# A change to a kernel

A Trainium2 kernel in raw Bass. Each change is traced through the code before it is run; then its result is given, and at the end why.

## The inputs

The reference program's inputs, by name, type and shape:

~~~text
L0_attn_x: float32 [8, 512, 256]
L0_attn_w_down_q: float32 [128, 256]
L0_attn_w_down_kv: float32 [128, 256]
L0_attn_w_up_q: float32 [1024, 128]
L0_attn_w_up_k: float32 [1024, 128]
L0_attn_w_up_v: float32 [1024, 128]
L0_attn_w_out: float32 [256, 1024]
L0_attn_ln_scale: float32 [256]
L0_attn_ln_bias: float32 [256]
L0_ffn_w1: float32 [1024, 256]
L0_ffn_b1: float32 [1024]
L0_ffn_w2: float32 [256, 1024]
L0_ffn_b2: float32 [256]
L1_attn_Wq: float32 [256, 256]
L1_attn_Wk: float32 [256, 256]
L1_attn_Wv: float32 [256, 256]
L1_attn_Wo: float32 [256, 256]
L1_ffn_Wg: float32 [256, 8]
L1_ffn_bg: float32 [8]
L1_ffn_W1: float32 [8, 256, 1024]
L1_ffn_b1: float32 [8, 1024]
L1_ffn_W2: float32 [8, 1024, 256]
L1_ffn_b2: float32 [8, 256]
~~~

## The kernel

This version passes the check below. Parts that the changes do not touch are left out, as marked.

~~~python
from contextlib import ExitStack
import numpy as np
import concourse.bass as bass
from concourse import mybir
F32 = mybir.dt.float32
F32R = mybir.dt.float32r
ALU = mybir.AluOpType
ACT = mybir.ActivationFunctionType
AX = mybir.AxisListType
P = 128
B, S, D = 8, 512, 256
T = B * S
NT = S // P
KC = D // P
H0, DH = 16, 64
NP = H0 // 2
FF = 1024
# ... lines 18 to 22 left out
TB = TILE // P
MAX_TRIPS = T // TILE
CAP = T + TILE
DW = D + 16
# ... lines 27 to 34 left out
PE, DVE, ACTE, POOL = range(WORKERS)
# ... lines 36 to 41 left out
    def sb(self, name, shape, dt=F32):
        return self.ctx.enter_context(self.nc.sbuf_tensor(f"{self.name}_{name}", shape, dt))
# ... lines 44 to 47 left out
    def sem(self, name):
        s = self.lasting(name)
        self.cleared.append(s)
        return s
# ... lines 52 to 66 left out
def layer_norm(nc, dve, x, out, stats, mean_var, var_eps, std, rstd, shift, ready, done, root_done):
    sem, n = done
# ... lines 69 to 75 left out
    nc.vector.tensor_scalar(var_eps, mean_var[:, :, 1], EPS, None, ALU.add).then_inc(sem, 1)
# ... lines 77 to 79 left out
    nc.vector.scalar_tensor_tensor(out=shift, in0=mean_var[:, :, 0], scalar=-1.0, in1=rstd,
                                   op0=ALU.mult, op1=ALU.mult).then_inc(sem, 1)
    dve.wait_ge(sem, n + 2 * tiles + 3)
    for t in range(tiles):
        nc.vector.tensor_scalar(out[:, t, :], x[:, t, :], rstd[:, t:t + 1], shift[:, t:t + 1],
                                ALU.mult, ALU.add).then_inc(sem, 1)
# ... lines 86 to 92 left out
def stage_f(nc, x, w1_rows, w1_t, w2_t, b1, b2, wd_t, ln_sb, ident_d, part, latents):
    with ExitStack() as ctx:
        st = Stage(nc, ctx, "f")
        sb, bank = st.sb, st.bank
        spent = []
        def sem(name):
            spent.append(st.lasting(name))
            return spent[-1]
# ... lines 101 to 114 left out
        x_t = [sb(f"x_t{i}", [P, NT, D]) for i in range(2)]
# ... lines 116 to 144 left out
        pT = [bank(f"pT{c}") for c in range(KC)]
# ... lines 146 to 203 left out
        with nc.Block() as block:
            @block.sync
            def _(sp):
                half = FF // 2
                rows = w1_rows.rearrange("(m p) d -> p m d", p=P)
                turned = w1_t.rearrange("(c p) f -> p c f", p=P)
                sp.dma_start(x_t[0][:], tokens(x, 0)).then_inc(x_in[0], 16)
                sp.dma_start(ident[:], ident_d).then_inc(ident_in, 16)
                sp.dma_start(w1s[:, :, 0:half], turned[:, :, 0:half]).then_inc(w1s_in[0], 16)
# ... lines 213 to 216 left out
                sp.dma_start(w1s[:, :, half:], turned[:, :, half:]).then_inc(w1s_in[1], 16)
                sp.dma_start(w1r[:, MC // 2:, :], rows[:, MC // 2:, :]).then_inc(w1r_in[1], 16)
                sp.dma_start(x_t[1][:], tokens(x, 1)).then_inc(x_in[1], 16)
# ... lines 220 to 222 left out
                def load(b):
                    sp.wait_ge(sum_done, b - 1)
                    sp.dma_start(x_t[b % 2][:], tokens(x, b)).then_inc(x_in[b % 2], 16)
# ... lines 226 to 230 left out
                for b in range(B + 2):
# ... lines 232 to 237 left out
                    if b < B:
                        sp.wait_ge(c_lo_done, 2 * b + 2)
                        sp.dma_start(latent(latents, b), c_parts[b % 2][:].bitcast(F32)).then_inc(latents_out[b % 2], 16)
                    if b == 2:
                        sp.wait_ge(latents_out[0], 16)
                        sp.dma_start(latent(latents, B), latent(latents, 0)).then_inc(spare_done, 16)
# ... lines 244 to 249 left out
            def _(pool):
                def spread_base(b):
# ... lines 252 to 256 left out
                    for t in range(NT):
                        nc.gpsimd.tensor_scalar(diag[:, t, :], ident[:], rstd2[:, 1, t:t + 1], None,
                                                ALU.mult).then_inc(diag_done, 1)
# ... lines 260 to 262 left out
                    nc.gpsimd.tensor_tensor(base[b % RB][:], x_t[b % 2][:], xn[b % 2][:],
                                            ALU.add).then_inc(sum_done, 1)
# ... lines 265 to 267 left out
                    nc.gpsimd.tensor_tensor(base[b % RB][:], base[b % RB][:], b2_rows[:],
                                            ALU.add).then_inc(base_done, 1)
                def result(q):
# ... lines 271 to 275 left out
                    nc.gpsimd.tensor_tensor(out[q % RO][:], y[q % 2][:], base[b % RB][:, 2 * i:2 * i + 2, :],
                                            ALU.add).then_inc(out_done, 1)
# ... lines 278 to 280 left out
                for c in range(KC):
                    span = slice(2 * c * P, 2 * (c + 1) * P)
                    nc.gpsimd.tensor_scalar(wd_s[:, span], wd[:, span], ln[:, 0, c:c + 1], None,
                                            ALU.mult).then_inc(wd_scaled, 1)
# ... lines 285 to 298 left out
            def _(act):
# ... lines 300 to 302 left out
                def x_high(b):
                    for c in range(KC):
                        act.wait_ge(xT_done, KC * b + c + 1)
                        nc.scalar.copy(xT_hi[b % 2][:, c, :], pT[c][:]).then_inc(xT_hi_done, 1)
                def columns(b):
                    act.wait_ge(spread_done, b + 1)
                    nc.scalar.copy(cols[b % 2][:], pT[0][:]).then_inc(cols_done, 1)
# ... lines 310 to 360 left out
            def _(dve):
                def moments(b):
                    dve.wait_ge(x_in[b % 2], 16 * (b // 2 + 1))
                    for t in range(NT):
                        nc.vector.bn_stats(stats[:, t, :], x_t[b % 2][:, t, :]).then_inc(norm, 1)
# ... lines 366 to 369 left out
                    nc.vector.tensor_scalar(var2[:, 0, :], mean_var[:, :, 1], EPS, None, ALU.add).then_inc(norm, 1)
# ... lines 371 to 373 left out
                    nc.vector.tensor_tensor(share[:], mean_var[:, :, 1], inv_var[:], ALU.mult).then_inc(norm, 1)
                    dve.wait_ge(norm, normed(b, SHARE))
                    nc.vector.tensor_scalar(var2[:, 1, :], share[:], EPS, None, ALU.add).then_inc(norm, 1)
                def normalise(b):
                    dve.wait_ge(root, b + 1)
                    if b:
                        dve.wait_ge(diag_done, NT * b)
                    nc.vector.reciprocal(rstd2[:], std2[:]).then_inc(norm, 1)
                    dve.wait_ge(norm, normed(b, ROOTS))
                    nc.vector.scalar_tensor_tensor(out=shift[:], in0=mean_var[:, :, 0], scalar=-1.0,
                                                   in1=rstd2[:, 0, :], op0=ALU.mult, op1=ALU.mult).then_inc(norm, 1)
                    dve.wait_ge(norm, normed(b, SHIFT))
                    if b >= 2:
                        dve.wait_ge(sum_done, b - 1)
                    for t in range(NT):
                        nc.vector.tensor_scalar(xn[b % 2][:, t, :], x_t[b % 2][:, t, :], rstd2[:, 0, t:t + 1],
                                                shift[:, t:t + 1], ALU.mult, ALU.add).then_inc(norm, 1)
                def x_low(b):
                    for c in range(KC):
                        dve.wait_ge(xT_hi_done, KC * b + c + 1)
                        nc.vector.tensor_tensor(xT_lo[b % 2][:, c, :], pT[c][:], xT_hi[b % 2][:, c, :],
                                                ALU.subtract).then_inc(xT_lo_done, 1)
                def means(h):
                    dve.wait_ge(w1r_in[h], 16)
                    span = slice(h * MC // 2, (h + 1) * MC // 2)
                    nc.vector.tensor_reduce(alpha1[:, span], w1r[:, span, :], AX.X, ALU.add,
                                            apply_absolute_value=True).then_inc(alpha1_done, 1)
                    dve.wait_ge(alpha1_done, 2 * h + 1)
                    nc.vector.tensor_scalar(alpha1[:, span], alpha1[:, span], 1.0 / D, None,
                                            ALU.mult).then_inc(alpha1_done, 1)
                def scale(b, i):
# ... lines 405 to 408 left out
                    nc.vector.tensor_tensor(scaled[i][:], pC[:], cols[b % 2][:], ALU.mult).then_inc(scaled_done, 1)
                def latent_low(b, i):
                    dve.wait_ge(c_hi_done, 2 * b + i + 1)
                    nc.vector.scalar_tensor_tensor(out=c_parts[b % 2][:, 2 + i, :], in0=scaled[i][:],
                                                   scalar=c_bias[:, i:i + 1], in1=c_parts[b % 2][:, i, :],
                                                   op0=ALU.add, op1=ALU.subtract).then_inc(c_lo_done, 1)
                def weigh(q):
# ... lines 416 to 418 left out
                    nc.vector.tensor_tensor(y[q % 2][:], pY[q % 2][:], alpha2[:], ALU.mult).then_inc(y_done, 1)
                moments(0)
                normalise(0)
# ... lines 422 to 425 left out
                for b in range(B):
                    for m in range(MC):
# ... lines 428 to 438 left out
                        if b + 1 < B and m == 1:
                            normalise(b + 1)
# ... lines 441 to 454 left out
                    if not b:
                        dve.wait_ge(sums_done, 1)
                        for i in range(2):
                            nc.vector.tensor_scalar(alpha2[:, i, :], pY[0][:, 0, :], 1.0 / FF, None,
                                                    ALU.mult).then_inc(alpha2_done, 1)
# ... lines 460 to 466 left out
            def _(pe):
                def transposes(b):
# ... lines 469 to 471 left out
                    for c in range(KC):
                        for t in range(NT):
                            last = nc.tensor.transpose(pT[c][:, t * P:(t + 1) * P],
                                                       xn[b % 2][:, t, c * P:(c + 1) * P], ident[:])
                        last.then_inc(xT_done, 1)
                def spread(b):
                    pe.wait_ge(diag_done, NT * (b + 1))
                    pe.wait_ge(xT_lo_done, KC * b + 1)
                    for t in range(NT):
                        last = nc.tensor.matmul(pT[0][:, t * P:(t + 1) * P], ones[:], diag[:, t, :],
                                                start=True, stop=True)
                    last.then_inc(spread_done, 1)
# ... lines 484 to 504 left out
                def down(b, m):
                    t, half = m // 2, m % 2
                    q = 2 * b + t // 2
                    if t == 0:
                        pe.wait_ge(g_lo_done, MC * b + (half + 1) * MC // 2)
                    if not t % 2 and not half and q >= 2:
                        pe.wait_ge(y_done, q - 1)
                    last = halves(b, t, half)
                    if t % 2 and half:
# ... lines 514 to 517 left out
                for b in range(B):
                    pe.wait_ge(xT_lo_done, KC * (b + 1))
                    for m in range(MC):
# ... lines 521 to 528 left out
                        if not b and m == 0:
# ... lines 530 to 537 left out
                            spread(0)
# ... lines 539 to 544 left out
                        if b + 1 < B and m == 6:
                            spread(b + 1)
# ... lines 547 to 551 left out
                        last.then_inc(sums_done, 1)
                        pe.wait_ge(sign2_done, 1)
                        pe.wait_ge(alpha2_done, 2)
                for m in range(MC):
                    down(B - 1, m)
                pe.wait_ge(down_done, 2 * B)
    return spent
# ... lines 559 to 565 stand in the diff
        ident = sb("ident", [P, P])
        neg_blocks = sb("neg_blocks", [P, NT, P])
        ones = sb("ones", [P, P], F32R)
        row_of = sb("row_of", [P, GROUP, DH])
        wo = sb("wo", [P, NP * D])
        cos = sb("cos", [P, S])
        sin = sb("sin", [P, S])
        names = {"q": (wq_t, WQK), "k": (wk_t, WQK), "v": (wv_t, H0 * DH)}
        w_hi = {n: sb(f"w{n}_hi", [P, f], F32R) for n, (_, f) in names.items()}
# ... lines 575 to 584 stand in the diff
        spare_done = sem("spare_done")
        latents_in = sem("latents_in")
        round_done = [sem(f"round_done{i}") for i in range(2)]
        round_read = [sem(f"round_read{i}") for i in range(2)]
        cos_done = sem("cos_done")
        swapped_in = sem("swapped_in")
        rope_done = sem("rope_done")
# ... lines 592 to 598 left out
        inv_done = sem("inv_done")
        inv_out = sem("inv_out")
        inv_in = sem("inv_in")
        att_out = sem("att_out")
        norm_done = sem("norm_done")
        v_out = sem("v_out")
        part_in = sem("part_in")
        stored = sem("stored")
        raw = {n: sb(f"raw_{n}", [P, f]) for n, (_, f) in names.items()}
        x_t = sb("x_t", [P, NT, D])
# ... lines 609 to 619 left out
        inv = sb("inv", [P, S])
        inv_by_head = sb("inv_by_head", [P, GROUP, S])
        RA = 14
        att = sb("att", [P, RA, S])
        pT = st.bank("pT", (P, 2, S))
        pA = st.bank("pA")
        pD = st.bank("pD")
        pG = [st.bank(f"pG{i}", (P, 2, S)) for i in range(2)]
        rounds = {}
        def number(*what):
            rounds[what] = len(rounds)
        def out_at(u, t):
            b, p = divmod(u, NP)
            return (b - 1, 2 * (p - 3) + t - 1) if b >= 1 and p in (3, 4) and t in (1, 2) else None
        def values_at(u, t):
            b, p = divmod(u, NP)
            if p == 1 and t in (1, 2):
                return b, 1, t - 1
            if p == NP - 1 and t in (1, 2) and b + 1 < B:
                return b + 1, 0, t - 1
            return None
        for u in (0, 1):
            number("qk", u)
        for i in range(2):
            number("values", 0, 0, i)
        for t in range(NT):
            number("max", 0, t)
        number("neg", 0)
        for u in range(UNITS):
            for t in range(NT):
                if t == 0 and u + 2 < UNITS:
                    number("qk", u + 2)
                if u + 1 < UNITS:
                    number("max", u + 1, t)
                if out_at(u, t):
                    number("out", *out_at(u, t))
                if values_at(u, t):
# ... lines 657 to 664 stand in the diff
            return pG[n % 2], round_read[n % 2]
        def wait_read(eng, *what):
            n = rounds[what]
            eng.wait_ge(round_read[n % 2], n // 2 + 1)
        with nc.Block() as block:
            @block.sync
            def _(sp):
                def latents_for(b):
                    if b >= 1:
                        wait_filled(sp, "qk", NP * b - 1)
                    sp.dma_start(c[:].bitcast(F32), latent(latents, b)).then_inc(latents_in, 16)
                def part_for(b):
                    if b >= 1:
# ... lines 678 to 684 stand in the diff
                    if u >= 1:
                        sp.wait_ge(rope_done, u)
                    for i in range(4):
                        to, frm = slice(32 * i, 32 * i + 32), slice(32 * (i ^ 1), 32 * (i ^ 1) + 32)
                        sp.dma_start(swapped[to, :, :], by_sin[frm, :, :]).then_inc(swapped_in, 16)
                def spread(g):
                    sp.wait_ge(inv_done, 2 * g + 2)
                    for h in range(2):
                        sp.dma_start(inverses[g % 2, h, :, :], inv[64 * h:64 * h + GROUP, :]).then_inc(inv_out, 16)
                    sp.wait_ge(inv_out, 32 * (g + 1))
                    if g >= 1:
                        sp.wait_ge(norm_done, 2 * g)
                    for h in range(2):
                        sp.dma_start(inv_by_head[64 * h:64 * h + 64, :, :],
                                     inverses[g % 2, h, :, :].unsqueeze(0).to_broadcast([64, GROUP, S])).then_inc(inv_in, 16)
# ... lines 700 to 704 left out
                for dst, src in ((sin, rope_s), (cos, rope_c)):
                    sp.dma_start(dst[:], src).then_inc(tables_in, 16)
                raw_for("v")
                for dst, src in ((ident, ident_d), (neg_blocks, neg_blocks_d)):
                    sp.dma_start(dst[:], src).then_inc(masks_in, 16)
                swap(0)
# ... lines 711 to 716 stand in the diff
                        swap(u + 2)
                    if u % GROUP == 0 and u >= GROUP:
                        spread(u // GROUP - 1)
                    if b >= 1 and p == 6:
                        store(b - 1)
                        part_for(b)
                    if p == NP - 3 and b + 1 < B:
                        latents_for(b + 1)
# ... lines 725 to 731 stand in the diff
            @block.tensor
            def _(pe):
                def begin(*what):
                    n = rounds[what]
                    if n >= 2:
                        pe.wait_ge(round_read[n % 2], n // 2)
                    return pG[n % 2], round_done[n % 2]
                def queries_and_keys(u):
                    b, p = divmod(u, NP)
# ... lines 741 to 747 left out
                def values(b, half, i):
                    pair, done = begin("values", b, half, i)
                    pe.wait_ge(latents_in, 16 * (b + 1))
                    cols = slice(half * 512, half * 512 + 512)
# ... lines 752 to 769 left out
                def shifted(u, t):
# ... lines 771 to 777 left out
                    for i, (k, q) in enumerate(((lo, hi), (hi, lo), (hi, hi))):
                        for h in range(2):
                            rows = slice(64 * h, 64 * h + 64)
                            nc.tensor.matmul(pT[:, h, :], k[rows, 1, ks], q[rows, 0, :], start=(i == 0), stop=False)
                    if t == 0:
                        wait_read(pe, "neg", u)
                    for h in range(2):
                        rows = slice(64 * h, 64 * h + 64)
                        last = nc.tensor.matmul(pT[:, h, :], ones[rows, :], neg_max[rows, u % 2, :, :],
                                                start=False, stop=True)
                    last.then_inc(st_done, 1)
                def weigh(u, t):
                    n = NT * u + t
                    b, p = divmod(u, NP)
                    if t == 0:
                        pe.wait_ge(v_out, 4 * (2 * b + p // 4 + 1))
                        if u >= 1:
                            pe.wait_ge(att_out, u)
                    pe.wait_ge(exp_done, n + 1)
                    for h in range(2):
                        last = nc.tensor.matmul(pA[64 * h:64 * h + 64, :], v[:, t, p, h, :], pr[:, n % RP, h, :],
                                                start=(t == 0), stop=(t == NT - 1))
                    last.then_inc(pv_done, 1)
                def collect_sums(u):
                    pe.wait_ge(summed, 3 * u + 3)
                    if u % GROUP == 0 and u >= GROUP:
                        pe.wait_ge(inv_done, 2 * (u // GROUP))
                    for h in range(2):
                        last = nc.tensor.matmul(pD[64 * h:64 * h + 64, :], row_of[:, u % GROUP, :], total[:, u % 2, h, :],
                                                start=(u % GROUP == 0), stop=(u % GROUP == GROUP - 1))
                    last.then_inc(den_done, 1)
                def project_out(b, t):
                    pair, done = begin("out", b, t)
                    if not b and not t:
                        pe.wait_ge(wo_in, 16)
                    pe.wait_ge(norm_done, NP // 2 * (b + 1))
                    ts = slice(t * P, (t + 1) * P)
                    for p in range(NP):
# ... lines 816 to 821 stand in the diff
                pe.wait_ge(w_lo_done, 3)
                for i in range(2):
                    values(0, 0, i)
                for t in range(NT):
                    scores(0, t)
                pe.wait_ge(masks_in, 32)
                transpose_maxima(0)
                pe.wait_ge(fills, 3 + GROUP)
                for u in range(UNITS):
                    for t in range(NT):
                        if t == NT - 1 and u + 1 < UNITS:
# ... lines 833 to 838 left out
                        if t == 0 and u + 2 < UNITS:
# ... lines 840 to 842 left out
                        if t < NT - 1 and u + 1 < UNITS:
                            scores(u + 1, t)
                        if out_at(u, t):
                            project_out(*out_at(u, t))
                        if values_at(u, t):
                            values(*values_at(u, t))
                    if u + 1 < UNITS:
# ... lines 850 to 857 stand in the diff
                    pair, read = wait_filled(dve, "qk", u)
                    if u >= 1:
                        dve.wait_ge(swapped_in, 64 * u)
                    if u >= 2:
                        dve.wait_ge(qk_lo_done, u - 1)
                    nc.vector.tensor_tensor(by_sin[:], pair[:], sin[:].unsqueeze(1).to_broadcast([P, 2, S]), ALU.mult)
                    nc.vector.tensor_tensor(by_cos[:, u % 2, :, :], pair[:], cos[:].unsqueeze(1).to_broadcast([P, 2, S]),
                                            ALU.mult).then_inc(read, 1)
# ... lines 866 to 868 left out
                def negate(u):
# ... lines 870 to 872 left out
                    nc.vector.tensor_tensor(neg_max[:, u % 2, :, :], pair[:, 0, 0:P].unsqueeze(1).to_broadcast([P, NT, P]),
                                            neg_blocks[:], ALU.mult).then_inc(read, 1)
                def invert(g, half):
                    cols = slice(half * S // 2, (half + 1) * S // 2)
                    dve.wait_ge(den_done, GROUP * (g + 1))
                    if g >= 1:
                        dve.wait_ge(inv_out, 32 * g)
                    nc.vector.reciprocal(inv[:, cols], pD[:, cols]).then_inc(inv_done, 1)
                def normalise(k):
                    dve.wait_ge(inv_in, 32 * (2 * k // GROUP + 1))
                    dve.wait_ge(att_out, 2 * k + 2)
                    two = slice(2 * k % RA, 2 * k % RA + 2)
                    nc.vector.tensor_tensor(att[:, two, :], att[:, two, :],
                                            inv_by_head[:, 2 * k % GROUP:2 * k % GROUP + 2, :],
                                            ALU.mult).then_inc(norm_done, 1)
                def add_out(b, t):
                    pair, read = wait_filled(dve, "out", b, t)
                    dve.wait_ge(part_in, 16 * (b + 1))
                    nc.vector.tensor_tensor(x_t[:, t, :], pair[:, 0, 0:D], x_t[:, t, :], ALU.add).then_inc(read, 1)
                for s in spent:
# ... lines 893 to 904 left out
                for u in range(UNITS):
                    g = u // GROUP - 1
                    for t in range(NT):
                        if t == 0 and u + 2 < UNITS:
                            rotate(u + 2)
                        if u + 1 < UNITS:
                            maximum(u + 1, t)
                        if t == 1 and u % GROUP == 0 and g >= 0:
                            invert(g, 0)
                        if out_at(u, t):
                            add_out(*out_at(u, t))
                    if u + 1 < UNITS:
                        negate(u + 1)
                    if g >= 0 and u % GROUP == 0:
                        invert(g, 1)
                    if g >= 0 and u % GROUP in (1, 2):
# ... lines 921 to 930 stand in the diff
                    act.wait_ge(rope_done, u + 1)
                    if u >= RQ:
                        act.wait_ge(st_done, NT * (u - RQ + 1))
                    nc.scalar.copy(qk_hi[:, u % RQ, :, :], by_cos[:, u % 2, :, :]).then_inc(qk_hi_done, 1)
                def values(b, half, i):
                    pair, read = wait_filled(act, "values", b, half, i)
                    if b >= 1:
                        act.wait_ge(pv_done, NT * (NP * (b - 1) + 4 * half + 4))
                    for j in range(2):
                        last = nc.scalar.copy(v[:, 2 * i + j, 4 * half:4 * half + 4, :, :],
                                              pair[:, j, :].rearrange("p (h o d) -> p h o d", o=2, d=DH))
                        last.then_inc(v_out, 1)
                    act.wait_ge(v_out, 4 * (2 * b + half) + 2 * i + 2)
                    act.sem_inc(read, 1)
                def take_values(u):
                    act.wait_ge(pv_done, NT * (u + 1))
                    if u >= RA:
                        wait_filled(act, "out", (u - RA) // NP, NT - 1)
                    nc.scalar.copy(att[:, u % RA, :], pA[:]).then_inc(att_out, 1)
# ... lines 950 to 955 left out
                for u in range(UNITS):
                    for t in range(NT):
# ... lines 958 to 962 left out
                        nc.scalar.activation(pr[:, n % RP, :, :], pT[:], ACT.Exp, scale=SCALE).then_inc(exp_done, 1)
# ... lines 964 to 967 left out
                        if t == NT - 1 and u + 2 < UNITS:
                            qk_high(u + 2)
                take_values(UNITS - 1)
            @block.gpsimd
            def _(pool):
                def rope(u):
                    pool.wait_ge(swapped_in, 64 * (u + 1))
                    wait_read(pool, "qk", u)
                    nc.gpsimd.tensor_tensor(by_cos[:, u % 2, :, :], by_cos[:, u % 2, :, :], swapped[:],
                                            ALU.add).then_inc(rope_done, 1)
# ... lines 978 to 983 left out
                def add_up(u, t):
# ... lines 985 to 991 left out
                    nc.gpsimd.tensor_tensor(total[:, u % 2, :, :], before, pr[:, n % RP, :, :],
                                            ALU.add).then_inc(summed, 1)
# ... lines 994 to 997 left out
                for g in range(GROUP):
                    nc.gpsimd.memset(row_of[:, g, g:DH:GROUP], 1.0).then_inc(fills, 1)
# ... lines 1000 to 1002 left out
                for u in range(UNITS):
                    if u >= 1:
                        add_up(u - 1, NT - 1)
                    if u + 1 < UNITS:
# ... lines 1007 to 1009 left out
                    if u + 2 < UNITS:
                        rope(u + 2)
                add_up(UNITS - 1, NT - 1)
NC1 = KC
VG = D + NE
CL = 32
def stage_b(nc, wq_t, wk_t, wvg_t, wo_t, bg, own2_d, causal_d, blocks_d, before_d, ident_d,
            lower_d, ids_d, starts_d, thresholds_d, weights, x1, out, dens, invs, rows, dispatch):
    with ExitStack() as ctx:
        st = Stage(nc, ctx, "b")
        sb, sem = st.sb, st.lasting
# ... lines 1021 to 1024 left out
        before = sb("before", [P, NE, NE])
        bg_row = sb("bg_row", [P, NE])
        wo = sb("wo", [P, 4, D])
        names = {"q": (wq_t, KC * D), "k": (wk_t, KC * D), "v": (wvg_t, KC * VG)}
# ... lines 1029 to 1031 left out
        RX = 4
        x_t = sb("x_t", [P, RX, NT, D])
# ... lines 1034 to 1048 left out
        part = sb("part", [P, NC1, 8, CL])
# ... lines 1050 to 1065 left out
        prior = sb("prior", [P, NT + 1, NE])
# ... lines 1067 to 1075 left out
        pG = [st.bank(f"pG{i}") for i in range(2)]
        pA = st.bank("pA", (P, 4, S))
# ... lines 1078 to 1087 left out
        round_read = [sem(f"round_read{i}") for i in range(2)]
# ... lines 1089 to 1108 left out
        norm_done = sem("norm_done")
# ... lines 1110 to 1121 left out
        rounds = {}
        def number(*what):
            rounds[what] = len(rounds)
        def number_slot(b, t):
            for c in range(NC1):
                if t < 3:
                    number("xqk"[t], b, c)
            if t == 3:
                for i in range(NT):
                    number("v", b, i)
                for c in range(NC1):
                    number("k_nat", b, c)
        for t in range(NT):
            number_slot(0, t)
        for b in range(B + 1):
            for t in range(NT):
                if b < B and t == 2:
                    number("rank", b)
                if b + 1 < B:
                    number_slot(b + 1, t)
                if b >= 1 and t >= 2:
                    for i in (2 * t - 4, 2 * t - 3):
                        number("out", b - 1, i)
        def wait_filled(eng, *what):
            n = rounds[what]
            eng.wait_ge(round_done[n % 2], n // 2 + 1)
            return pG[n % 2], round_read[n % 2]
        def wait_read(eng, *what):
            n = rounds[what]
            eng.wait_ge(round_read[n % 2], n // 2 + 1)
        with nc.Block() as block:
            @block.sync
            def _(sp):
                def load(b):
                    if b >= RX:
                        sp.wait_ge(stored[b % RX], 16 * (b // RX))
                    sp.dma_start(x_t[:, b % RX, :, :], tokens(x1, b)).then_inc(x_in[b % RX], 16)
                def invert(b):
# ... lines 1160 to 1166 left out
                    if b >= 1:
                        sp.wait_ge(norm_done, NT * b)
# ... lines 1169 to 1178 left out
                def store(b):
                    wait_read(sp, "out", b, NT - 1)
                    sp.dma_start(tokens(out, b), x_t[:, b % RX, :, :]).then_inc(stored[b % RX], 16)
                load(0)
                sp.dma_start(ident[:], ident_d).then_inc(ident_in, 16)
                for i, (n, (src, _)) in enumerate(names.items()):
                    sp.dma_start(raw[n][:], src).then_inc(raw_in[i], 16)
                later = ((own2, own2_d), (causal, causal_d), (blocks, blocks_d), (before, before_d), (bg_row, bg), (wo, wo_t),
# ... lines 1187 to 1204 left out
            def _(pe):
                def begin(*what):
                    n = rounds[what]
                    if n >= 2:
                        pe.wait_ge(round_read[n % 2], n // 2)
                    return pG[n % 2], round_done[n % 2]
# ... lines 1211 to 1238 left out
                def scores(b, t):
                    n = NT * b + t
                    ts = slice(t * P, (t + 1) * P)
                    for c in range(NC1):
# ... lines 1243 to 1247 left out
                        for i in range(4):
                            rows = slice(32 * i, 32 * i + 32)
                            last = nc.tensor.matmul(pA[:, i, 2 * P * c:2 * P * (c + 1)].rearrange("p (o q) -> p o q", o=2),
# ... lines 1251 to 1291 left out
                def project_out(b, t):
                    bank, done = begin("out", b, t)
                    pe.wait_ge(norm_done, NT * b + t + 1)
                    for g in range(4):
                        last = nc.tensor.matmul(bank[:, 0:D], o[:, b % 2, g, t * P:(t + 1) * P], wo[:, g, :],
                                                start=(g == 0), stop=(g == 3))
                    last.then_inc(done, 1)
# ... lines 1299 to 1340 left out
            def _(dve):
                def norm_variance(b):
                    dve.wait_ge(x_in[b % RX], 16 * (b // RX + 1))
                    for t in range(NT):
                        nc.vector.bn_stats(stats[:, t, :], x_t[:, b % RX, t, :]).then_inc(ln_step, 1)
# ... lines 1346 to 1349 left out
                    nc.vector.tensor_scalar(small[:, 0, :], mean_var[:, :, 1], EPS, None, ALU.add).then_inc(ln_step, 1)
                def norm(b):
# ... lines 1352 to 1358 left out
                    nc.vector.scalar_tensor_tensor(out=shift, in0=mean_var[:, :, 0], scalar=-1.0, in1=rstd,
                                                   op0=ALU.mult, op1=ALU.mult).then_inc(ln_step, 1)
                    dve.wait_ge(ln_step, LN_ALL * b + 2 * NT + 3)
                    for t in range(NT):
                        nc.vector.tensor_scalar(xm[:, b % RM, t, 0:D], x_t[:, b % RX, t, :], rstd[:, t:t + 1],
                                                shift[:, t:t + 1], ALU.mult, ALU.add).then_inc(ln_step, 1)
# ... lines 1365 to 1368 left out
                def feature(w, b, c):
# ... lines 1370 to 1373 left out
                    nc.vector.scalar_tensor_tensor(out=(qT if w == "q" else kT)[:, b % 2, c, :], in0=bank[:], scalar=0.0,
                                                   in1=ex[:, c, :], op0=ALU.max, op1=ALU.add).then_inc(read, 1)
                def mask(b, t):
# ... lines 1377 to 1380 left out
                    nc.vector.tensor_tensor(a[:, n % 2, :, :, :, :].rearrange("p i c o q -> p (i c o) q"),
                                            pA[:].rearrange("p i (h q) -> p (i h) q", q=P),
                                            causal[:].unsqueeze(1).to_broadcast([P, H1, P]), ALU.mult).then_inc(masked, 1)
                def take_state(b, t):
# ... lines 1385 to 1393 left out
                    nc.vector.tensor_tensor(part[:] if t else state[:, 0, :, :, :], pS[:],
                                            blocks[:].unsqueeze(1).to_broadcast([P, NC1, 8, CL]),
                                            ALU.mult).then_inc(state_out, 1)
# ... lines 1397 to 1401 left out
                def normalise(b, t):
                    dve.wait_ge(inv_in, 64 * (b + 1))
                    ts = slice(t * P, (t + 1) * P)
                    nc.vector.tensor_tensor(o[:, b % 2, :, ts], o[:, b % 2, :, ts], inv_rows[:, :, ts],
                                            ALU.mult).then_inc(norm_done, 1)
                def add_out(b, t):
                    bank, read = wait_filled(dve, "out", b, t)
                    nc.vector.tensor_tensor(x_t[:, b % RX, t, :], bank[:, 0:D], x_t[:, b % RX, t, :],
                                            ALU.add).then_inc(read, 1)
# ... lines 1411 to 1443 left out
                def count_tiles():
# ... lines 1445 to 1449 left out
                    nc.vector.tensor_reduce(n_trips[:], above[:], AX.X, ALU.add).then_inc(counted, 1)
                    dve.wait_ge(counted, 3)
                    nc.vector.tensor_scalar(trips[:], n_trips[:], 1.0, None, ALU.add).then_inc(counted, 1)
                    nc.vector.tensor_scalar(rest[:], n_trips[:], 1.0, float(CHUNKS - 1), ALU.add, ALU.min).then_inc(counted, 1)
# ... lines 1454 to 1582 left out
            def _(pool):
# ... lines 1584 to 1588 left out
                def own_queries(b):
                    for c in range(NC1):
# ... lines 1591 to 1593 left out
                        for i in range(2):
                            nc.gpsimd.tensor_scalar(q_own[:, b % 2, c, i, :], qT[:, b % 2, c, :], own2[:, i:i + 1], None,
                                                    ALU.mult).then_inc(q_own_done, 1)
                def add_state(b, t):
# ... lines 1598 to 1602 left out
                    nc.gpsimd.tensor_tensor(state[:, t, :, :, :], state[:, t - 1, :, :, :], part[:],
                                            ALU.add).then_inc(state_sum, 1)
                def add_chosen(b):
# ... lines 1606 to 1611 left out
                    for t in range(NT):
                        pool.wait_ge(prior_step, (NT + 1) * b + t + 1)
                        nc.gpsimd.tensor_tensor(prior[:, t + 1, :], prior[:, t, :], sel[:, t, :], ALU.add).then_inc(prior_step, 1)
                def find_slots(b):
# ... lines 1616 to 1621 left out
                    step(1, nc.gpsimd.tensor_tensor(ranks[:, 0:NT, :], ranks[:, 0:NT, :], starts[:], ALU.add))
                    for i, chosen in enumerate((first, sel)):
                        step(2 + i, nc.gpsimd.tensor_tensor(place[:, i, :, :], ranks[:, 0:NT, :], chosen[:], ALU.mult))
                    for n, w in enumerate((4, 2, 1)):
                        step(4 + n, nc.gpsimd.tensor_tensor(place[:, :, :, 0:w], place[:, :, :, 0:w], place[:, :, :, w:2 * w], ALU.add))
# ... lines 1627 to 1635 left out
                nc.gpsimd.tensor_scalar(pad[:, :, D:D + 1], ids[:, 0:TB].unsqueeze(2), float(T), None, ALU.add).then_inc(fills, 1)
# ... lines 1637 to 1662 left out
def stage_c(nc, weights, b1, b2, rows, out, dispatch):
    with ExitStack() as ctx:
        st = Stage(nc, ctx, "c")
        sb, sem = st.sb, st.lasting
        ident, trips, rest, late = dispatch.ident, dispatch.trips, dispatch.rest, dispatch.late
        RW = 3
# ... lines 1669 to 1674 left out
        x_t = sb("x_t", [P, TB, DW])
# ... lines 1676 to 1729 left out
        with nc.Block() as block:
            @block.sync
            def _(sp):
                def load(at):
                    seen(sp, x_free, 1)
                    sp.dma_start(x_t[:], rows[bass.ds(at, TILE), :].rearrange("(t p) d -> p t d", p=P)).then_inc(x_in, 16)
# ... lines 1736 to 1745 left out
            def _(pe):
                def transposes():
                    seen(pe, x_in, 16)
                    for c in range(KC):
                        for t in range(TB):
                            last = nc.tensor.transpose(pX[c][:, t * P:(t + 1) * P], x_t[:, t, c * P:(c + 1) * P], ident[:])
# ... lines 1752 to 1810 left out
            def _(dve):
# ... lines 1812 to 1825 left out
                for e in range(NE):
                    with dve.Fori(0, tiles_of(dve, e)) as i:
# ... lines 1828 to 1837 left out
                        for t in range(TB):
# ... lines 1839 to 1841 left out
                            nc.vector.tensor_tensor(y[:, t, :], pY[t][:], b2_row[:, e, :], ALU.add).then_inc(y_done, 1)
# ... lines 1843 to 1845 left out
            def _(pool):
                def split_high(e, at, wide=CHUNK):
                    w, part = e % RW, bass.ds(at, wide)
                    nc.gpsimd.tensor_copy(w_hi[w][:, part], raw[w][:, part]).then_inc(w_step, 1)
                def split_low(e, at, wide=CHUNK):
                    w, part = e % RW, bass.ds(at, wide)
                    seen(pool, w_step, 1)
                    nc.gpsimd.tensor_tensor(w_lo[w][:, part], raw[w][:, part], w_hi[w][:, part],
# ... lines 1854 to 1858 left out
                def send():
# ... lines 1860 to 1863 left out
                    for t in range(TB):
                        if t == TB - 1:
                            seen(pool, y_done, TB)
                        pool.indirect_dma_start(out=out, out_offset=bass.IndirectOffsetOnAxis(ap=ids[:, t:t + 1], axis=0),
                                                in_=y[:, t, :], in_offset=None, compute_op=ALU.add).then_inc(y_sent, 16)
# ... lines 1869 to 1900 left out
def rope_tables():
    inv_freq = 1.0 / 10000.0 ** (np.arange(0, DH, 2, dtype=np.float32) / DH)
    freqs = np.outer(np.arange(S, dtype=np.float32), inv_freq)[:, (2 * np.arange(32)) % 32].T
    c, s = np.cos(freqs), np.sin(freqs)
    return (np.ascontiguousarray(np.concatenate([c, c, c, c])).astype(np.float32),
            np.ascontiguousarray(np.concatenate([s, -s, s, -s])).astype(np.float32))
def neg_blocks():
    m = np.zeros((P, NT, P), np.float32)
    for h in range(2):
# ... lines 1910 to 1915 stand in the diff
        for j in range(4):
            h = 8 * (g // 2) + 2 * j + g % 2
            w[j, :DE, g, :] = m[DE * h:DE * h + DE]
    return w.reshape(P, 4, m.shape[1])
def lay_out(a):
    even, odd = np.arange(0, DH, 2), np.arange(1, DH, 2)
    rows = (DH * np.arange(H0)[:, None] + np.concatenate([even, odd])[None]).ravel()
    by_chunk = lambda m: m.reshape(-1, P, m.shape[-1]).transpose(1, 0, 2).reshape(P, -1)
    down = np.stack([a["L0_attn_w_down_q"], a["L0_attn_w_down_kv"]])
    cos, sin = rope_tables()
    return {
# ... lines 1927 to 1931 left out
        "b2": np.broadcast_to(a["L0_ffn_b2"], (P, D)),
        "ident_d": np.eye(P, dtype=np.float32),
        "wd_t": down.reshape(2, P, KC, P).transpose(3, 2, 0, 1).reshape(P, -1),
        "wq_t": a["L0_attn_w_up_q"][rows].T,
        "wk_t": a["L0_attn_w_up_k"][rows].T,
        "wv_t": a["L0_attn_w_up_v"].T,
        "wo_t": by_chunk(a["L0_attn_w_out"].T),
        "ln_sb": np.stack([a["L0_attn_ln_scale"].reshape(KC, P), a["L0_attn_ln_bias"].reshape(KC, P)]).transpose(2, 0, 1),
# ... lines 1940 to 1945 stand in the diff
        "l1_wo": by_group(a["L1_attn_Wo"].T),
        "bg": np.broadcast_to(a["L1_ffn_bg"], (P, NE)),
        "own2_d": np.repeat(np.tile(np.eye(2, dtype=np.float32), (4, 1)), DE, axis=0),
        "causal_d": np.triu(np.ones((P, P), np.float32)),
        "blocks_d": np.repeat(np.repeat(np.eye(8, dtype=np.float32), DE, axis=0)[:, :, None], CL, axis=2),
        "weights": np.concatenate([
            a["L1_ffn_W1"].reshape(NE, KC, P, FF).transpose(0, 2, 1, 3).reshape(NE, P, -1),
            a["L1_ffn_W2"].reshape(NE, MC, P, D).transpose(0, 2, 1, 3).reshape(NE, P, -1)], 2).reshape(NE * P, WIDE),
        "e_b1": a["L1_ffn_b1"].reshape(NE, MC, P).transpose(2, 0, 1),
        "e_b2": np.broadcast_to(a["L1_ffn_b2"], (P, NE, D)),
        "ids": np.arange(T, dtype=np.float32).reshape(TT, P).T,
        "starts": np.broadcast_to(CAP * np.arange(NE, dtype=np.float32), (P, NT, NE)),
        "thresholds": np.broadcast_to(TILE * np.arange(1, MAX_TRIPS, dtype=np.float32), (P, NE, MAX_TRIPS - 1)),
        "lower_d": np.triu(np.ones((P, P), np.float32), 1),
        "before_d": np.broadcast_to(np.tril(np.ones((NE, NE)), -1).astype(np.float32), (P, NE, NE)),
# ... lines 1961 to 1963 left out
        def sb(name, shape, dt=F32):
            return ctx.enter_context(nc.sbuf_tensor(f"d_{name}", shape, dt))
# ... lines 1966 to 1971 left out
            self.scores = early.enter_context(nc.sbuf_tensor("d_scores", [P, 2, 4, NC1, 2, P], F32))
            self.own = early.enter_context(nc.sbuf_tensor("d_own", [P, 2, NC1, 2, S], F32))
        self.w_hi = sb("w_hi", [P, WIDE], F32R)
        self.w_lo = sb("w_lo", [P, WIDE], F32R)
SCRATCH = {"part": (T, D), "x1": (T + S, D), "latents": ((B + 1) * P, 4 * S), "inverses": (2, 2, GROUP, S),
           "dens": (2, 4, 4 * S), "invs": (2, 4, 4 * S), "rows": (NE * CAP, DW)}
def program(nc, aps):
# ... lines 1979 to 1985 stand in the diff
                        "thresholds weights x1 out dens invs rows"), dispatch)
        stage_c(nc, *of("weights e_b1 e_b2 rows out"), dispatch)
def kernel(**inputs):
    import concourse.bacc as bacc
    from concourse.bass_utils import run_bass_kernel_spmd
    arrays = {n: np.ascontiguousarray(v) for n, v in lay_out({k: np.asarray(v) for k, v in inputs.items()}).items()}
# ... lines 1992 to 1999 left out
~~~

## The check

Each version is built for the chip and then run in the instruction-level simulator with its race detector on. The run must end, and the outputs must be finite and agree with the reference within bounds. A version can fail by a data race, a semaphore race, a deadlock, NaN or inf, wrong values, a read of memory that it has not written, or a refusal by the build. The simulator fills memory that was never written with NaN and refuses most reads of bytes that still belong to an earlier tile.

## Change 1, to the kernel above

~~~diff
--- before.py
+++ after.py
@@ -559,7 +559,7 @@
 WQK = P * NP
 UNITS = B * NP
 GROUP = 4
-def stage_a(nc, spent, wq_t, wk_t, wv_t, wo_t, rope_c, rope_s, neg_blocks_d, ident_d, part, latents, inverses, x1):
+def stage_a(nc, spent, wq_t, wk_t, wv_t, wo_t, rope_c, rope_s, neg_blocks_d, ident_d, one_row_d, part, latents, inverses, x1):
     with ExitStack() as ctx:
         st = Stage(nc, ctx, "a")
         sb, sem = st.sb, st.lasting
@@ -575,10 +575,16 @@
         w_lo = {n: sb(f"w{n}_lo", [P, f], F32R) for n, (_, f) in names.items()}
         v = sb("v", [P, NT, NP, 2, DH])
         row_max = sb("row_max", [P, 2, 2, DH])
+        one_row = sb("one_row", [P, GROUP, P])
         raw_in = {n: sem(f"raw_{n}_in") for n in names}
         tables_in = sem("tables_in")
         masks_in = sem("masks_in")
         wo_in = sem("wo_in")
+        one_row_in = sem("one_row_in")
+        last_spread = sem("last_spread")
+        last_norm = sem("last_norm")
+        last_out = sem("last_out")
+        last_added = sem("last_added")
         w_split = sem("w_split")
         w_lo_done = sem("w_lo_done")
         fills = sem("fills")
@@ -657,8 +663,8 @@
                     number("values", *values_at(u, t))
             if u + 1 < UNITS:
                 number("neg", u + 1)
-        for t in range(NT):
-            number("out", B - 1, t)
+        spread_bank = [pT[:, 0, :], pT[:, 1, :], pA[:], pD[:]]
+        last_bank = [pG[t // 2][:, t % 2, 0:D] for t in range(NT)]
         def wait_filled(eng, *what):
             n = rounds[what]
             eng.wait_ge(round_done[n % 2], n // 2 + 1)
@@ -678,7 +684,10 @@
                         sp.wait_ge(stored, 16 * b)
                     sp.dma_start(x_t[:], tokens(part, b)).then_inc(part_in, 16)
                 def store(b):
-                    wait_read(sp, "out", b, NT - 1)
+                    if b == B - 1:
+                        sp.wait_ge(last_added, NT)
+                    else:
+                        wait_read(sp, "out", b, NT - 1)
                     sp.dma_start(tokens(x1, b), x_t[:]).then_inc(stored, 16)
                 def swap(u):
                     wait_read(sp, "qk", u)
@@ -711,6 +720,7 @@
                 swap(1)
                 part_for(0)
                 sp.dma_start(wo[:], wo_t).then_inc(wo_in, 16)
+                sp.dma_start(one_row[:], one_row_d).then_inc(one_row_in, 16)
                 for u in range(UNITS):
                     b, p = divmod(u, NP)
                     if u + 2 < UNITS:
@@ -725,7 +735,6 @@
                     if u == 2 * NP:
                         sp.wait_ge(stored, 16)
                         sp.dma_start(tokens(x1, B), tokens(x1, 0)).then_inc(spare_done, 16)
-                spread(UNITS // GROUP - 1)
                 store(B - 1)
                 sp.wait_ge(stored, 16 * B)
                 sp.wait_ge(spare_done, 16)
@@ -816,6 +825,25 @@
                         last = nc.tensor.matmul(pair[:, 0, 0:D], att[:, (NP * b + p) % RA, ts], wo[:, p * D:(p + 1) * D],
                                                 start=(p == 0), stop=(p == NP - 1))
                     last.then_inc(done, 1)
+                def project_last(half):
+                    if not half:
+                        pe.wait_ge(norm_done, NP // 2 * (B - 1) + NP // 4)
+                        for n in (len(rounds) - 2, len(rounds) - 1):
+                            pe.wait_ge(round_read[n % 2], n // 2 + 1)
+                    for p in range(half * NP // 2, (half + 1) * NP // 2):
+                        if half:
+                            pe.wait_ge(last_norm, p - NP // 2 + 1)
+                        for t in range(NT):
+                            last = nc.tensor.matmul(last_bank[t], att[:, (NP * (B - 1) + p) % RA, t * P:(t + 1) * P],
+                                                    wo[:, p * D:(p + 1) * D], start=(p == 0), stop=(p == NP - 1))
+                            if p == NP - 1:
+                                last.then_inc(last_out, 1)
+                def spread_last():
+                    pe.wait_ge(one_row_in, 16)
+                    pe.wait_ge(inv_done, 2 * (UNITS // GROUP))
+                    pe.wait_ge(att_out, UNITS)
+                    for g in range(GROUP):
+                        nc.tensor.matmul(spread_bank[g], one_row[:, g, :], inv[:], start=True, stop=True).then_inc(last_spread, 1)
                 pe.wait_ge(w_lo_done, 2)
                 for u in (0, 1):
                     queries_and_keys(u)
@@ -850,8 +878,9 @@
                         transpose_maxima(u + 1)
                 weigh(UNITS - 1, NT - 1)
                 collect_sums(UNITS - 1)
-                for t in range(NT):
-                    project_out(B - 1, t)
+                project_last(0)
+                spread_last()
+                project_last(1)
             @block.vector
             def _(dve):
                 def rotate(u):
@@ -921,10 +950,15 @@
                         normalise(2 * g + u % GROUP - 1)
                 for half in range(2):
                     invert(UNITS // GROUP - 1, half)
-                for k in (UNITS // 2 - 2, UNITS // 2 - 1):
-                    normalise(k)
+                dve.wait_ge(att_out, UNITS)
+                dve.wait_ge(part_in, 16 * B)
+                for g in range(GROUP):
+                    u = UNITS - GROUP + g
+                    dve.wait_ge(last_spread, g + 1)
+                    nc.vector.tensor_tensor(att[:, u % RA, :], att[:, u % RA, :], spread_bank[g], ALU.mult).then_inc(last_norm, 1)
                 for t in range(NT):
-                    add_out(B - 1, t)
+                    dve.wait_ge(last_out, t + 1)
+                    nc.vector.tensor_tensor(x_t[:, t, :], last_bank[t], x_t[:, t, :], ALU.add).then_inc(last_added, 1)
             @block.scalar
             def _(act):
                 def qk_high(u):
@@ -1910,6 +1944,12 @@
         for t in range(NT):
             m[DH * h + t, t, :] = -1.0
     return m
+def one_rows():
+    m = np.zeros((P, GROUP, P), np.float32)
+    for g in range(GROUP):
+        for h in range(2):
+            m[DH * h + g, g, DH * h:DH * h + DH] = 1.0
+    return m
 def by_group(m):
     w = np.zeros((4, CL, 4, m.shape[1]), np.float32)
     for g in range(4):
@@ -1940,6 +1980,7 @@
         "rope_c": cos,
         "rope_s": sin,
         "neg_blocks": neg_blocks(),
+        "one_row": one_rows(),
         "l1_wq": by_chunk(a["L1_attn_Wq"].T),
         "l1_wk": by_chunk(a["L1_attn_Wk"].T),
         "l1_wvg": by_chunk(np.concatenate([a["L1_attn_Wv"].T, a["L1_ffn_Wg"]], 1)),
@@ -1979,7 +2020,7 @@
     def of(names):
         return [aps[n] for n in names.split()]
     spent = stage_f(nc, *of("x w1_rows w1_t w2_t b1 b2 wd_t ln_sb ident_d part latents"))
-    stage_a(nc, spent, *of("wq_t wk_t wv_t wo_t rope_c rope_s neg_blocks ident_d part latents inverses x1"))
+    stage_a(nc, spent, *of("wq_t wk_t wv_t wo_t rope_c rope_s neg_blocks ident_d one_row part latents inverses x1"))
     with ExitStack() as ctx:
         dispatch = Dispatch(nc, ctx)
         stage_b(nc, *of("l1_wq l1_wk l1_wvg l1_wo bg own2_d causal_d blocks_d before_d ident_d lower_d ids starts "
~~~

### Trace

1. Hunks in order.
   - `stage_a` gains the parameter `one_row_d`.
   - A new SBUF tile `one_row` [128,4,128] fp32 (2 KiB per partition) and five semaphores: `one_row_in`, `last_spread`, `last_norm`, `last_out`, `last_added`.
   - The four rounds `("out", B-1, t)` leave `rounds`; `spread_bank` names pT[0], pT[1], pA, pD; `last_bank` names the four banks of pG.
   - `store(B-1)` waits on `last_added`.
   - SP loads `one_row`, and `spread(15)` is removed.
   - PE gains `project_last` and `spread_last`, replacing four `project_out` calls.
   - DVE replaces `normalise(30)`, `normalise(31)` and four `add_out` calls.
   - The host adds `one_rows()`, the key `"one_row"`, and the name in `of(...)`.

2. Names. The parameter order has `neg_blocks_d, ident_d, one_row_d, part`; the call string reads `neg_blocks ident_d one_row part`. The positions agree, and the host array (128,4,128) has the tile's shape. Lines 1992 to 1999, which build the inputs, are left out; `lay_out` does supply the key.

3. Space. Growth is 2 KiB per partition. RQ, RP and several tiles sit in left-out lines, so no total can be formed. Five semaphores are added to a count that is also not printed.

4. PSUM shapes. pT is (P,2,S) fp32, two 2 KiB banks; pA and pD one each; pG two pairs, four banks: 2+1+1+4 = 8. `spread_bank` entries are 512 fp32 wide, one full bank. `last_bank[t]` is 256 fp32, at the start of its own bank. Could the interleaved accumulation in `project_last` (p outer, t inner) clear a neighbour's bits? The Trainium skill's PSUM page says a first matmul clears only its own 2 KiB bank over the quadrants written. The four groups lie in four banks, so they stay independent.

5. Does `project_last(0)` overwrite pG before its readers end? The last rounds by hand: at u=62, t=3 numbers `("max",63,3)`, and then `("neg",63)`. At u=63, p=7: `out_at` needs p in (3,4), `values_at` needs b+1<B, and max and neg need u+1<UNITS; nothing is numbered. The final two rounds have opposite parity. PE waits `round_read[n % 2], n // 2 + 1` for both, and `begin` kept each parity sequential. Every pG reader has therefore finished.

6. Dangling references to the removed rounds? ACT's `wait_filled(act, "out", (u - RA) // NP, NT - 1)` at u=63 gives 49//8 = 6. `out_at` goes up to b-1 = 6. `store(7)` no longer looks one up. No KeyError arises.

7. `norm_done`. DVE's loop calls `normalise(2g + u%4 - 1)` for u%4 in (1,2), g = u//4 - 1. First: u=5, k=0; middle: u=30, g=6, k=13; last: u=62, g=14, k=29. That is 30 increments. PE's wait is 4*7 + 2 = 30. p = 0..3 are units 56..59, slots 0..3, which are exactly k=28 and 29. `normalise(29)` waits `inv_in` 32*(58//4+1) = 480, met by spreads 0..14, the last issued at u=60.

8. Waits lost with `spread(15)`. It raised `inv_out` and `inv_in` to 512. `invert(15, …)` needs `inv_out` 32*15 = 480, which spread 14 supplies. Apart from `spread(15)` itself, the only readers of 512 were `normalise(30)` and `normalise(31)`, which are gone. `inv_by_head` is not read for group 15, and spread 14's writes into it are awaited by the two remaining normalises.

9. `spread_last` banks.
   - pT: was the last exp read over? `weigh(63,3)` waits `exp_done` 256 on PE itself earlier.
   - pA: `take_values(63)` reads it; PE waits `att_out` 64.
   - pD: both final inverts read it; PE waits `inv_done` 2*16 = 32, the full count.
   
   That same wait orders the `inv` read after its write. `one_row` has its own load and a wait of 16.

10. Values. Could zeros in `one_row` meet inf or NaN in unused rows of `inv`? `row_of[:, g, g:DH:GROUP] = 1.0` sends unit g's sum to every row with d%4 = g, so all 64 rows per half hold softmax sums, and both column halves are inverted. Zero times finite is zero. `m[64h+g, g, 64h:64h+64] = 1` yields inv[64h+g] on the 64 partitions of head h, which is what `inv[64 * h:64 * h + GROUP, :]` broadcast before. Unit 60+g takes g, matching u % GROUP.

11. Operand legality. The matmul is K=128, M=128, N=512, fp32 on both sides like `att` with `wo`. DVE multiplies an SBUF operand with one PSUM operand into SBUF, and the final add likewise has one PSUM input. Both are allowed.

12. DVE on `att` slots 4..7 (units 60..63). ACT wrote them, and DVE waits `att_out` 64. Older PE reads of those slots belong to units 46..49; ACT waited for their projections before overwriting. PE reads the new values after `last_norm` 1, 2, 3, 4 for p = 4..7. Meanwhile `project_last(0)` touches slots 0..3 only.

13. Could a DVE read meet a PE write in one bank? DVE reads `spread_bank[g]` after its own `last_spread` g+1, while PE writes later spread banks or pG. DVE reads `last_bank[t]` after `last_out` t+1, which fires on that bank's last matmul (p=7); remaining matmuls target the banks t+1 and up. The skill's TensorE page says matmuls complete in program order, so each count names its bank.

14. Deadlock walk. PE runs weigh, `collect_sums(63)` (`den_done` 64), then half 0, whose `norm_done` 30 DVE reached before its inverts. DVE inverts after `den_done`; ACT copies pA after `pv_done` 256; PE spreads; DVE multiplies; PE finishes half 1; DVE adds; SP stores at `last_added` 4. No wait points back.

15. `x_t` and ending. `part_for(7)` is issued at u=62 after `store(6)`; DVE waits `part_in` 128 before the adds. `store(7)` waits all four increments, then `stored` reaches 128. The old wait on the `out` round is fully replaced.

16. Weighing. No fault was found. The riskiest access is the reuse of pD and pA for the spread, closed by `pe.wait_ge(inv_done, 2 * (UNITS // GROUP))` and `pe.wait_ge(att_out, UNITS)`. The remaining doubt is the 2 KiB of SBUF, whose total is not printed. The forecast is that the version will pass.

Verdict before the run: it passes the check (chance of passing: 87 in 100).

### Result

The version passed the check. It also gave the right result on a Trainium2 chip.

## Why change 1 passed

A near version failed with a data race:

~~~text
RaceCondition: Single-core race (core 0)
READ(a_x_t) without proper synchronization with prior op WRITE(a_x_t) that updates a_part_in to 128, but this READ only waited on a_part_in >= 112. The prior op is SDMA packets on HWDGE queue of SP (qSPDynamicHW) engines 0,1,2,3,4,5,6,7,8,9,10,11,12,13,14,15 (#394 on engine 0).
Prior Instruction I-2916 :  SP DMACopy wait:S[a_stored]>=112 out=[dt.float32@a_x_t_set:[[1024, 128], [256, 4], [1, 256]]] in=[dt.float32@mid_part_set+917504:[[256, 128], [32768, 4], [1, 256]]] queue=qSPDynamicHW mode=Copy oob_is_err=True cce_op=AluOpType.bypass single_packet=False ant_dge_precooked=True  update:S[a_part_in]+=16
[cut]
~~~

From that version to this one:

~~~diff
--- before.py
+++ after.py
@@ -952,4 +952,5 @@
                     invert(UNITS // GROUP - 1, half)
                 dve.wait_ge(att_out, UNITS)
+                dve.wait_ge(part_in, 16 * B)
                 for g in range(GROUP):
                     u = UNITS - GROUP + g
~~~

The easiest place to break was the final add into `x_t`. The removed `add_out(B - 1, t)` calls carried `dve.wait_ge(part_in, 16 * (b + 1))`, which for b = 7 is 128. The new loop waits only `last_out` before it reads `x_t[:, t, :]`, and no matmul says anything about the DMA that fills `x_t`.

The near version shows the gap. Its message names a WRITE of `a_x_t` by I-2916, an SP DMA that raises `a_part_in` to 128, against a READ that had waited only for 112. The 112 is 16*7, the wait of `add_out(6, t)`. The reading instruction is cut off; it is likely the new final add. The only differing line, `dve.wait_ge(part_in, 16 * B)`, asks for 128, and DVE meets it before the spread multiplies and the adds.

The rule, from the message and from the Trainium skill's page on DMA, is that only the full completion count shows that the data has landed.

The other reuses hold by printed lines: pT by `exp_done` 256, pD by `inv_done` 32, pA by `att_out` 64, pG by the two `round_read` waits, the `att` slots by `last_norm`, and the store by `last_added`.

The trace in hindsight. The forecast was right. Step 15 decided it: "DVE waits `part_in` 128 before the adds" is the very line that the near version lacked. Step 16 ranked the reuse of pD and pA as riskiest, while the near run broke at `x_t`; the trace had closed that too. Steps 2 and 3 rested partly on left-out lines: how the inputs are built, the SBUF total and the semaphore total. The result settles these for the build, and the chip run gave the right result.

To carry over. When a helper call is removed and its arithmetic is written out elsewhere, list every wait inside the helper, here `part_in` in `add_out`, and for each one that the new code still needs find it, or the wait that replaces it, with the last batch's count, before the new read.
